# A change to a kernel

A Trainium2 kernel in raw Bass. Each change is traced through the code before it is run; then its result is given, and at the end why.

## The inputs

From the reference program:

~~~python
kernel_name = 'mk_seq_postln_d1_jaxref_r8_6379e1'
_drawn_inputs = setup_inputs
def setup_inputs(seed: int=0):
    np.random.seed(seed)
    _w = jnp.asarray
    def _L0_attn_setup():
        import jax, jax.numpy as jnp
        import numpy as np
        B, S, D_MODEL = (4, 256, 128)
        NUM_HEADS, HEAD_DIM = (16, 64)
        EPS = 1e-06
        key = jax.random.key(seed)
        ks = jax.random.split(key, 6)
        hd = NUM_HEADS * HEAD_DIM
        scale_in = 1.0 / np.sqrt(D_MODEL)
        scale_hd = 1.0 / np.sqrt(hd)
        return {'x': jax.random.normal(ks[0], (B, S, D_MODEL), dtype=jnp.float32), 'w_q': jax.random.normal(ks[1], (D_MODEL, hd), dtype=jnp.float32) * scale_in, 'w_k': jax.random.normal(ks[2], (D_MODEL, hd), dtype=jnp.float32) * scale_in, 'w_v': jax.random.normal(ks[3], (D_MODEL, hd), dtype=jnp.float32) * scale_in, 'w_proj': jax.random.normal(ks[4], (hd, D_MODEL), dtype=jnp.float32) * scale_hd, 'b_proj': jax.random.normal(ks[5], (D_MODEL,), dtype=jnp.float32) * 0.01, 'ln_gamma': jnp.ones((D_MODEL,), dtype=jnp.float32), 'ln_beta': jnp.zeros((D_MODEL,), dtype=jnp.float32)}
    _L0_attn_in = _L0_attn_setup()
    def _L0_ffn_setup():
        import jax, jax.numpy as jnp
        import numpy as np
        DIM = 128
        HIDDEN = 384
        SCALE = 1.0 / 127.0
        def _dequant(w_int, dtype):
            return w_int.astype(dtype) * jnp.asarray(SCALE, dtype)
        key = jax.random.key(seed)
        k_x, k_g, k_u, k_d = jax.random.split(key, 4)
        x = jax.random.normal(k_x, (4, 256, DIM), dtype=jnp.float32)
        w_gate = jax.random.randint(k_g, (HIDDEN, DIM), -127, 128, dtype=jnp.int32)
        w_up = jax.random.randint(k_u, (HIDDEN, DIM), -127, 128, dtype=jnp.int32)
        w_down = jax.random.randint(k_d, (DIM, HIDDEN), -127, 128, dtype=jnp.int32)
        return {'x': x, 'w_gate': w_gate, 'w_up': w_up, 'w_down': w_down}
    _L0_ffn_in = _L0_ffn_setup()
    _d = {'L0_attn_x': _L0_attn_in['x'], 'L0_attn_w_q': _L0_attn_in['w_q'], 'L0_attn_w_k': _L0_attn_in['w_k'], 'L0_attn_w_v': _L0_attn_in['w_v'], 'L0_attn_w_proj': _L0_attn_in['w_proj'], 'L0_attn_b_proj': _L0_attn_in['b_proj'], 'L0_attn_ln_gamma': _L0_attn_in['ln_gamma'], 'L0_attn_ln_beta': _L0_attn_in['ln_beta'], 'L0_ffn_w_gate': _L0_ffn_in['w_gate'], 'L0_ffn_w_up': _L0_ffn_in['w_up'], 'L0_ffn_w_down': _L0_ffn_in['w_down']}
    _x0 = _d['L0_attn_x']
    _d['L0_attn_x'] = jax.random.normal(jax.random.fold_in(jax.random.key(seed), 1), (4, 1024, 128), dtype=_x0.dtype)
    del _x0
    return _d
def setup_inputs(seed=0):
    import zlib
    import numpy as np
    out = dict(_drawn_inputs(seed))
    spreads = {'L0_attn_ln_gamma': (1.0, 0.2), 'L0_attn_ln_beta': (0.0, 0.1)}
    factors = {'L0_attn_b_proj': 6.191}
    for name, (base, spread) in spreads.items():
        noise = np.random.default_rng([zlib.crc32(name.encode()), seed]).standard_normal(out[name].shape)
        drawn = base * np.exp(spread * noise) if base else spread * noise
        out[name] = jnp.asarray(drawn.astype(out[name].dtype))
    for name, factor in factors.items():
        out[name] = (out[name] * factor).astype(out[name].dtype)
    return out
~~~

## The kernel

This version passes the check below. Parts that the changes do not touch are left out, as marked.

~~~python
from contextlib import ExitStack
import concourse.bass as bass
from concourse import mybir
F32 = mybir.dt.float32
F16 = mybir.dt.float16
I32 = mybir.dt.int32
ALU = mybir.AluOpType
ACT = mybir.ActivationFunctionType
AX_X = mybir.AxisListType.X
ROWS = (slice(0, 64), slice(64, 128))
def attention_ffn_program(nc, x, w_q, w_k, w_v, w_proj, b_proj, ln_gamma, ln_beta, w_gate, w_up, w_down, out):
    B, S, D = x.shape
    HD = w_q.shape[1]
    HIDDEN = w_gate.shape[0]
    DH = 64
    T = B * S
    TILES = T // 128
    KT = S // 128
    PB = HD // 128
    PAIRS = B * PB
    HB = HIDDEN // 128
    GROUP = 512
    GT = GROUP // 128
    GROUPS = T // GROUP
    RING = 4
    W_SCALE = 64.0
    Q_SCALE = DH ** -0.5 / W_SCALE
    MAXJ = 2 * KT * 2
    assert D == 128 and S == 1024 and DH * 2 == 128 and PB == 8
    with ExitStack() as ctx:
        def sb(name, shape, dt):
            return ctx.enter_context(nc.sbuf_tensor(name, shape, dt))
        def sem(name):
            return ctx.enter_context(nc.semaphore(name))
# ... lines 35 to 38 left out
        wp_all = sb("wp_all", [128, PB, D], F32)
        x_slot = sb("x_slot", [128, 2, S], F16)
        w_slot = [sb(f"w_slot{s}", [128, 6, 128], F16) for s in range(2)]
        wp_slot = [sb(f"wp_slot{s}", [128, D], F32) for s in range(2)]
        q_hh = [[sb(f"q_hh{s}{h}", [128, S], F16) for h in range(2)] for s in range(2)]
        q_lm = [[sb(f"q_lm{s}{h}", [128, S], F16) for h in range(2)] for s in range(2)]
        k_hl = [[sb(f"k_hl{s}{h}", [128, S], F16) for h in range(2)] for s in range(2)]
        k_h1 = [[sb(f"k_h1{s}{h}", [128, S], F16) for h in range(2)] for s in range(2)]
        v_slot = [sb(f"v_slot{s}", [128, KT, 128], F32) for s in range(2)]
        probs = sb("probs", [128, RING, 2, S], F32)
        prob_sum = [sb(f"prob_sum{s}", [128, 2, S], F32) for s in range(2)]
        o_raw = sb("o_raw", [128, S], F32)
        o_norm = sb("o_norm", [128, S], F32)
        row_sum = sb("row_sum", [128, S], F32)
        row_inv = sb("row_inv", [128, S], F32)
        tile_max = sb("tile_max", [128, MAXJ // 2, 2], F32)
        max16 = sb("max16", [128, MAXJ // 2], F16)
        max_rows = sb("max_rows", [MAXJ // 2, 128], F16)
# ... lines 57 to 68 left out
        ffn_f = [stage[:, 3 * HD + (3 + k) * HIDDEN:3 * HD + (4 + k) * HIDDEN] for k in range(3)]
        x1_buf = [stage[:, s * GROUP:(s + 1) * GROUP] for s in range(2)]
        x1_t = [stage[:, (2 + s) * GROUP:(3 + s) * GROUP] for s in range(2)]
        sil = stage[:, 4 * GROUP:(4 + HB) * GROUP]
        h_buf = stage[:, (4 + HB) * GROUP:(4 + 2 * HB) * GROUP]
        t_buf, r1_buf, r2_buf, out_buf = ([m[:, s * GROUP:(s + 1) * GROUP] for s in range(2)]
                                          for m in (o_raw, o_norm, row_sum, row_inv))
        parts = [[sb(f"parts{k}{s}", [128, GT, 6], F32) for s in range(2)] for k in range(3)]
        mean_var = [[sb(f"mean_var{k}{s}", [128, GT, 2], F32) for s in range(2)] for k in range(3)]
        rstd = [[sb(f"rstd{k}{s}", [128, GT], F32) for s in range(2)] for k in range(3)]
        minus_half = sb("minus_half", [128, GT], F32)
        EPS = (1e-6, 1e-5, 1e-5)
        eps_tile = [sb(f"eps_tile{k}", [128, GT], F32) for k in range(3)]
        ps = ctx.enter_context(nc.psum_tensor("ps", [128, 4096], F32))
        score_ps = [ps[:, h * S:(h + 1) * S] for h in range(2)]
        o_ps = ps[:, 2048:3072]
# ... lines 85 to 107 left out
        wp_here = [sem(f"wp_here{s}") for s in range(2)]
# ... lines 109 to 119 left out
        v_kept = sem("v_kept")
# ... lines 121 to 124 left out
        m_rows = sem("m_rows")
# ... lines 126 to 129 left out
        o_kept = sem("o_kept")
        sum_spread = sem("sum_spread")
        sum_kept = sem("sum_kept")
        inverted = sem("inverted")
        o_normed = sem("o_normed")
        projected = sem("projected")
        y_added = sem("y_added")
# ... lines 137 to 150 left out
        downed = sem("downed")
        r2_ready = sem("r2_ready")
        out_ready = sem("out_ready")
        stored = [sem(f"stored{s}") for s in range(2)]
        NSUM = 2 * (KT - 1)
        LAST = PAIRS - 1
        MAX_TILES = (1, 1, 1, 1, 2)
        PROJECT_O_AT = (5, 4)
        O_TILES = 22
        block = ctx.enter_context(nc.Block())
        class Pair:
            def __init__(self, eng, i, off):
                self.eng, self.i, self.off, self.kept = eng, i, off, {}
            def times(self, n, more=0):
                if isinstance(self.i, int):
                    return (2 * self.i + self.off) * n + more
                if n not in self.kept:
                    self.kept[n] = self.eng.snap(self.i * (2 * n))
                return self.kept[n] + (self.off * n + more)
            def second(self, n, more=0):
                if isinstance(self.i, int):
                    return (2 * self.i + self.off) // 2 * n + more
                key = ("half", n)
                if key not in self.kept:
                    self.kept[key] = self.eng.snap(self.i * n)
                return self.kept[key] + (self.off // 2 * n + more)
            def batch(self, n, more=0):
                if isinstance(self.i, int):
                    return (2 * self.i + self.off) // PB * n + more
                return self.eng.snap((self.i + self.off // 2) // (PB // 2) * n + more)
            def step(self, by):
                other = Pair(self.eng, self.i, self.off + by)
                other.kept = self.kept
                return other
            def batch_cols(self):
                if isinstance(self.i, int):
                    b = (2 * self.i + self.off) // PB
                    return slice(b * S, (b + 1) * S)
                assert self.off in (0, 1)
                return bass.ds(self.eng.snap(self.i // (PB // 2) * S), S)
            def cols(self):
                if isinstance(self.i, int):
                    g = 2 * self.i + self.off
                    return slice(g * GROUP, (g + 1) * GROUP)
                return bass.ds(self.times(GROUP), GROUP)
            @property
            def early(self):
                return isinstance(self.i, int) and 2 * self.i + self.off < 2
            @property
            def parity(self):
                return self.off % 2
        def over_pairs(eng, pair):
            for k in range(3):
                pair(Pair(eng, k // 2, k % 2), k == 0, False)
            with eng.Fori(1, (PAIRS - 2) // 2) as i:
                kept = {}
                for off in (1, 2):
                    this = Pair(eng, i, off)
                    this.kept = kept
                    pair(this, False, False)
            pair(Pair(eng, LAST // 2, LAST % 2), False, True)
        def over_groups(eng, first_norm, second_norm, third_norm):
            def step(i, off, ahead):
                kept = {}
                for work, by in ((first_norm, 2), (second_norm, 1), (third_norm, 0)):
                    if work and by <= ahead:
                        g = Pair(eng, i, off + by)
                        g.kept = kept
                        work(g)
            if first_norm:
                first_norm(Pair(eng, 0, 0))
                first_norm(Pair(eng, 0, 1))
            if second_norm:
                second_norm(Pair(eng, 0, 0))
            step(0, 0, 2)
            step(0, 1, 2)
            with eng.Fori(1, GROUPS // 2 - 1) as i:
                step(i, 0, 2)
                step(i, 1, 2)
            step(GROUPS // 2 - 1, 0, 1)
            step(GROUPS // 2 - 1, 1, 0)
# ... lines 232 to 235 left out
        def _(sp):
            for b in range(B):
                sp.dma_start(x_tok[:, b * S:(b + 1) * S].rearrange("p (t d) -> p t d", d=D), x_t[b])\
                  .then_inc(x_loaded[b], 16)
            sp.wait_ge(w_high, 3)
            sp.wait_ge(w_low, 3)
            sp.dma_start(w_slot[0][:, :, :], w_split[:, 0, :, :]).then_inc(w_here[0], 16)
            sp.wait_ge(x_high, 1)
            sp.wait_ge(x_low, 1)
            sp.dma_start(x_slot[:, :, :], x_split[:, 0, :, :]).then_inc(x_here, 16)
            sp.wait_ge(wp_loaded, 16)
            sp.wait_ge(x_high, B)
            sp.wait_ge(x_low, B)
            def batch(b, first, last):
                n0 = b * PB if isinstance(b, int) else sp.snap(b * PB)
                for j in range(PB):
                    s = j % 2
                    if not (last and j == PB - 1):
                        if not (first and j == 0):
                            sp.wait_ge(v_proj, n0 + j)
                        sp.dma_start(w_slot[1 - s][:, :, :], w_split[:, (j + 1) % PB, :, :])\
                          .then_inc(w_here[1 - s], 16)
                    if not (first and j < 2):
                        sp.wait_ge(projected, n0 + (j - 1))
                    sp.dma_start(wp_slot[s][:, :], wp_all[:, j, :]).then_inc(wp_here[s], 16)
                    if j == PB - 1 and not last:
                        sp.wait_ge(v_proj, n0 + PB)
                        sp.dma_start(x_slot[:, :, :], x_split[:, bass.ds(b + 1, 1), :, :]
                                     .rearrange("p a l n -> p (a l) n")).then_inc(x_here, 16)
                    sp.wait_ge(m_rows, n0 + (j + 1))
                    if first and j < 2:
                        sp.wait_ge(padded, 8)
                    for h in range(2):
                        row = first_row[h]
                        sp.dma_start(q_lm[s][h][row:row + 1, :].rearrange("a (t n) -> a t n", n=128),
                                     max_rows[KT * h:KT * (h + 1), :])\
                          .then_inc(m_here[s], 16)
            batch(0, True, False)
            with sp.Fori(1, B - 1) as b:
                batch(b, False, False)
            batch(B - 1, False, True)
            with sp.Fori(0, GROUPS // 2) as i:
                for s in range(2):
                    sp.wait_ge(out_ready, i * 2 + (s + 1))
                    sp.dma_start(out_g[bass.ds(i * 2 + s, 1), :, :, :].rearrange("a p t d -> p (a t) d"),
                                 out_buf[s].rearrange("p (t d) -> p t d", d=D)).then_inc(stored[s], 16)
            for s in range(2):
                sp.wait_ge(stored[s], 16 * (GROUPS // 2))
        @block.gpsimd
        def _(pool):
            for k, m in enumerate((ident, neg_ident)):
                pool.memset(m[:, :], 0.0).then_inc(made, 1)
                pool.wait_ge(made, 2 * k + 1)
                pool.affine_select(out=m[:, :], in_=m[:, :], compare_op=ALU.not_equal, fill=-1.0 if k else 1.0,
                                   base=0, pattern=[[-1, 128]], channel_multiplier=1).then_inc(made, 1)
            pool.memset(ones64[:, :], 1.0).then_inc(consts, 1)
            pool.memset(minus_half[:, :], -0.5).then_inc(consts, 1)
            for k in range(3):
                pool.memset(eps_tile[k][:, :], EPS[k]).then_inc(consts, 1)
            pool.wait_ge(vec_loaded, 48)
            for b in range(B):
                cols = slice(b * S, (b + 1) * S)
                tiles = x_tok[:, cols].rearrange("p (t d) -> p t d", d=D)
                over = [128, KT, D]
                pool.wait_ge(x_loaded[b], 16)
                pool.tensor_tensor(y_tok[:, cols].rearrange("p (t d) -> p t d", d=D), tiles,
                                   b_all[:, :].unsqueeze(1).to_broadcast(over), ALU.add).then_inc(y_begun, 1)
                pool.wait_ge(x_turned, b + 1)
                pool.wait_ge(y_begun, 2 * b + 1)
                pool.tensor_tensor(tiles, tiles, beta_all[:, :].unsqueeze(1).to_broadcast(over), ALU.add)\
                    .then_inc(y_begun, 1)
            def pair(p, first, last):
                tot = prob_sum[p.parity]
                for kt in range(1, KT):
                    for h in range(2):
                        pool.wait_ge(exped, p.times(2 * KT, 2 * kt + h + 1))
                        if kt == 1 and not first:
                            pool.wait_ge(sum_spread, p.times(1, -1))
                        if kt == 1:
                            a = probs[:, 0, h, :]
                        else:
                            pool.wait_ge(summed, p.times(NSUM, 2 * (kt - 2) + h + 1))
                            a = tot[:, h, :]
                        pool.tensor_tensor(tot[:, h, :], a, probs[:, kt % RING, h, :], ALU.add).then_inc(summed, 1)
            over_pairs(pool, pair)
            pool.wait_ge(consts, 5)
            def rstd_of(g, k, joined, done):
                s = g.parity
                pool.wait_ge(joined, g.times(1, 1))
                pool.tensor_tensor(rstd[k][s][:, :], mean_var[k][s][:, :, 1], eps_tile[k][:, :], ALU.add)\
                    .then_inc(eps_added[k], 1)
                pool.wait_ge(eps_added[k], g.times(1, 1))
                pool.tensor_tensor(rstd[k][s][:, :], rstd[k][s][:, :], minus_half[:, :], ALU.pow).then_inc(done, 1)
            def first_norm(g):
                rstd_of(g, 0, norm_stats[0], rstd_done[0])
                s = g.parity
                pool.wait_ge(t_ready, g.times(1, 1))
                tiles = t_buf[s].rearrange("p (t d) -> p t d", d=D)
                pool.tensor_tensor(tiles, tiles, gamma_all[:, :].unsqueeze(1).to_broadcast([128, GT, D]), ALU.mult)\
                    .then_inc(gamma_done, 1)
                pool.wait_ge(gamma_done, g.times(1, 1))
                pool.tensor_tensor(r1_buf[s], t_buf[s], x_tok[:, g.cols()], ALU.add).then_inc(r1_ready, 1)
            def second_norm(g):
                rstd_of(g, 1, norm_stats[1], rstd_done[1])
            def third_norm(g):
                rstd_of(g, 2, norm_stats[2], rstd_done[2])
            over_groups(pool, first_norm, second_norm, third_norm)
        @block.scalar
        def _(act):
# ... lines 345 to 365 left out
            def keep_q(n):
                act.wait_ge(q_proj, n.times(1, 1))
                for h in range(2):
                    act.activation(q_hh[n.parity][h][ROWS[h], :], side[ROWS[h], :], ACT.Copy, scale=Q_SCALE)\
                       .then_inc(q_high, 1)
            def keep_k(n):
                act.wait_ge(k_proj, n.times(1, 1))
                for h in range(2):
                    act.activation(k_h1[n.parity][h][ROWS[h], :], side[ROWS[h], :], ACT.Copy, scale=1 / W_SCALE)\
                       .then_inc(k_high, 1)
            def keep_v(n):
                act.wait_ge(v_proj, n.times(1, 1))
                act.activation(v_slot[n.parity][:, :, :], side.rearrange("p (t n) -> p t n", n=128), ACT.Copy,
                               scale=1 / W_SCALE).then_inc(v_kept, 1)
            def keep_max_rows(n, first=False):
                act.wait_ge(m_turned, n.times(1, 1))
                if not first:
                    before = n.step(-1)
                    act.wait_ge(m_here[before.parity], before.second(32, 32))
                act.activation(max_rows[:, :], side[0:MAXJ // 2, 0:128], ACT.Copy).then_inc(m_rows, 1)
            def exp(p, kt, h, first):
                j = 2 * kt + h
                act.wait_ge(scores, p.times(2 * KT, j + 1))
                if kt >= RING:
                    act.wait_ge(weighed, p.times(KT, kt - RING + 1))
                    act.wait_ge(summed, p.times(NSUM, 2 * max(kt - RING - 1, 0) + h + 1))
                elif not first:
                    act.wait_ge(weighed, p.times(KT, kt - RING + 1))
                    act.wait_ge(summed, p.times(NSUM, 2 * (kt - RING) + h + 1))
                act.activation(probs[:, kt % RING, h, :], score_ps[h], ACT.Exp).then_inc(exped, 1)
            def keep_o(q, first):
                act.wait_ge(weighed, q.times(KT, KT))
                if not first:
                    act.wait_ge(o_normed, q.times(1))
                act.activation(o_raw[:, :], o_ps, ACT.Copy).then_inc(o_kept, 1)
            def keep_sum(q, first):
                act.wait_ge(sum_spread, q.times(1, 1))
                if not first:
                    act.wait_ge(inverted, q.times(KT))
                act.activation(row_sum[:, :], side, ACT.Copy).then_inc(sum_kept, 1)
            start = Pair(act, 0, 0)
            keep_q(start)
            keep_k(start)
            keep_v(start)
            keep_max_rows(start, True)
            def pair(p, first, last):
                n, q = p.step(1), p.step(-1)
                for kt in range(KT):
                    exp(p, kt, 0, first)
                    if kt == 0 and not last:
                        keep_q(n)
                    if kt == 1 and not last:
                        keep_v(n)
                    if kt == KT - 1 and not last:
                        keep_max_rows(n)
                    exp(p, kt, 1, first)
                    if kt == 0:
                        if not first:
                            keep_o(q, False)
                        if not last:
                            keep_k(n)
                    if kt == 1 and not first:
                        keep_sum(q, False)
            over_pairs(act, pair)
            end = Pair(act, LAST // 2, LAST % 2)
            keep_o(end, False)
            keep_sum(end, False)
            def turn_kept(g):
                act.wait_ge(x1_turned, g.times(1, 1))
                act.activation(x1_t[g.parity], turn_ps, ACT.Copy).then_inc(x1_t_kept, 1)
            def silu(g):
                act.wait_ge(gated, g.times(1, 1))
                act.wait_ge(h_ready, g.times(1))
                act.activation(sil, gate_ps, ACT.Silu).then_inc(silu_done, 1)
            over_groups(act, None, turn_kept, silu)
        @block.tensor
        def _(pe):
# ... lines 443 to 456 left out
            def project(n, k, done):
                w = w_slot[n.parity]
                for t, (wp, xp) in enumerate(((2 * k, 1), (2 * k + 1, 0), (2 * k, 0))):
                    for c in range(2):
                        mm = pe.matmul(side_bank[c], w[:, wp, :], x_slot[:, xp, c * 512:(c + 1) * 512],
                                       start=t == 0, stop=t == 2)
                mm.then_inc(done, 1)
            def project_q(n, first=False):
                pe.wait_ge(w_here[n.parity], n.second(16, 16))
                pe.wait_ge(x_here, n.batch(16, 16))
                if not first:
                    pe.wait_ge(m_rows, n.times(1))
                project(n, 0, q_proj)
            def project_k(n):
                pe.wait_ge(q_high, n.times(2, 2))
                pe.wait_ge(q_low, n.times(2, 2))
                project(n, 1, k_proj)
            def project_v(n):
                pe.wait_ge(k_high, n.times(2, 2))
                pe.wait_ge(k_low, n.times(2, 2))
                w = w_slot[n.parity]
                for t in range(KT):
                    for i, (wp, xp) in enumerate(((4, 1), (5, 0), (4, 0))):
                        mm = pe.matmul(side[:, t * 128:(t + 1) * 128], x_slot[:, xp, t * 128:(t + 1) * 128],
                                       w[:, wp, :], start=i == 0, stop=i == 2)
                mm.then_inc(v_proj, 1)
            def max_tiles(n, a, b):
                for c in range(a, b):
                    h, qt, half = c // (2 * KT), c // 2 % KT, c % 2
                    if c == 0:
                        pe.wait_ge(q_twin, n.times(2, 2))
                        pe.wait_ge(k_twin, n.times(2, 2))
                    if c >= 2:
                        pe.wait_ge(row_max, n.times(MAXJ, c - 1))
                    pe.matmul(side_bank[c % 2], q_hh[n.parity][h][:, qt * 128:(qt + 1) * 128],
                              k_hl[n.parity][h][:, half * 512:(half + 1) * 512], start=True, stop=True)\
                      .then_inc(max_scores, 1)
            def turn_max(n):
                pe.wait_ge(m_joined, n.times(1, 1))
                pe.matmul(side[0:MAXJ // 2, 0:128], max16[:, :], neg_ident[:, :], start=True, stop=True)\
                  .then_inc(m_turned, 1)
            def score_high(p, kt, h, first):
                j = 2 * kt + h
                if not (first and j < 2):
                    pe.wait_ge(exped, p.times(2 * KT, j - 1))
                s, keys = p.parity, slice(kt * 128, (kt + 1) * 128)
                for c in range(2):
                    pe.matmul(score_ps[h][:, c * 512:(c + 1) * 512], k_hl[s][h][:, keys],
                              q_hh[s][h][:, c * 512:(c + 1) * 512], start=True, stop=False)
            def score_low(p, kt, h):
                s, keys = p.parity, slice(kt * 128, (kt + 1) * 128)
                if kt == 0 and h == 0:
                    pe.wait_ge(m_here[s], p.second(32, 32))
                for c in range(2):
                    mm = pe.matmul(score_ps[h][:, c * 512:(c + 1) * 512], k_h1[s][h][:, keys],
                                   q_lm[s][h][:, c * 512:(c + 1) * 512], start=False, stop=True)
                mm.then_inc(scores, 1)
            def weigh(p, kt, first):
                pe.wait_ge(exped, p.times(2 * KT, 2 * kt + 2))
                if kt == 0:
                    pe.wait_ge(v_kept, p.times(1, 1))
                    if not first:
                        pe.wait_ge(o_kept, p.times(1))
                for c in range(2):
                    for h in range(2):
                        mm = pe.matmul(o_ps[ROWS[h], c * 512:(c + 1) * 512], v_slot[p.parity][:, kt, ROWS[h]],
                                       probs[:, kt % RING, h, c * 512:(c + 1) * 512],
                                       start=kt == 0, stop=kt == KT - 1)
                mm.then_inc(weighed, 1)
            def spread_sum(q, last):
                if not last:
                    pe.wait_ge(v_kept, q.times(1, 3))
                else:
                    pe.wait_ge(m_rows, PAIRS)
                pe.wait_ge(summed, q.times(NSUM, NSUM))
                for c in range(2):
                    for h in range(2):
                        mm = pe.matmul(side[ROWS[h], c * 512:(c + 1) * 512], ones64[:, :],
                                       prob_sum[q.parity][:, h, c * 512:(c + 1) * 512], start=True, stop=True)
                mm.then_inc(sum_spread, 1)
            def project_o(q):
                pe.wait_ge(o_normed, q.times(1, 1))
                pe.wait_ge(wp_here[q.parity], q.second(16, 16))
                for t in range(KT):
                    mm = pe.matmul(side[:, t * D:(t + 1) * D], o_norm[:, t * 128:(t + 1) * 128],
                                   wp_slot[q.parity][:, :], start=True, stop=True)
                mm.then_inc(projected, 1)
            start = Pair(pe, 0, 0)
            pe.wait_ge(ffn_kept, 3)
            project_q(start, True)
            project_k(start)
            project_v(start)
            pe.wait_ge(v_kept, 1)
            max_tiles(start, 0, MAXJ)
            turn_max(start)
            pe.wait_ge(padded, 8)
            pe.wait_ge(consts, 1)
            pe.wait_ge(q_low, 2)
            def pair(p, first, last):
                n, q = p.step(1), p.step(-1)
                c = 0
                for kt in range(KT):
                    score_high(p, kt, 0, first)
                    for point in range(5):
                        if point == 1:
                            score_low(p, kt, 0)
                        if point == 2:
                            score_high(p, kt, 1, first)
                        if point == 3:
                            score_low(p, kt, 1)
                        if point == 4:
                            if kt:
                                weigh(p, kt - 1, first)
                            elif not first:
                                weigh(q, KT - 1, False)
                        if kt == 0 and not last:
                            if point == 1:
                                project_q(n)
                            if point == 4:
                                project_k(n)
                        if kt == 1:
                            if point == 1 and not last:
                                project_v(n)
                            if point == 4 and not first:
                                spread_sum(q, last)
                        if (kt, point) == PROJECT_O_AT and not first:
                            if not last:
                                pe.wait_ge(row_max, n.times(MAXJ, c))
                            project_o(q)
                        if kt >= 2 and not last:
                            more = min(MAX_TILES[point], MAXJ - c)
                            if more:
                                if c == 0:
                                    if first:
                                        pe.wait_ge(v_kept, n.times(1, 1))
                                    else:
                                        pe.wait_ge(sum_kept, q.times(1, 1))
                                if not first and (kt, point) == PROJECT_O_AT:
                                    pe.wait_ge(y_added, q.times(1, 1))
                                max_tiles(n, c, c + more)
                                c += more
                        if kt == KT - 1 and point == 2 and not last:
                            turn_max(n)
            over_pairs(pe, pair)
            end = Pair(pe, LAST // 2, LAST % 2)
            weigh(end, KT - 1, False)
            pe.wait_ge(y_added, LAST)
            spread_sum(end, True)
            pe.wait_ge(sum_kept, LAST + 1)
            project_o(end)
            def turn(g):
                pe.wait_ge(x1_ready, g.times(1, 1))
                pe.wait_ge(x1_t_kept, g.times(1))
                for t in range(GT):
                    mm = pe.transpose(turn_ps[:, t * 128:(t + 1) * 128], x1_buf[g.parity][:, t * D:(t + 1) * D],
                                      ident[:, :])
                mm.then_inc(x1_turned, 1)
            def gate_up(g):
                pe.wait_ge(x1_t_kept, g.times(1, 1))
                pe.wait_ge(h_ready, g.times(1))
                for w_t, dst in ((wg_t, gate_ps), (wu_t, up_ps)):
                    for j in range(HB):
                        mm = pe.matmul(dst[:, j * GROUP:(j + 1) * GROUP], w_t[:, j, :], x1_t[g.parity],
                                       start=True, stop=True)
                mm.then_inc(gated, 1)
# ... lines 622 to 630 left out
            def second_norm(g):
                turn(g)
            def third_norm(g):
                gate_up(g)
                down(g)
# ... lines 636 to 638 left out
        def _(dve):
# ... lines 640 to 658 left out
            def part_q(n):
                s = n.parity
                dve.wait_ge(q_proj, n.times(1, 1))
                for h in range(2):
                    dve.wait_ge(q_high, n.times(2, h + 1))
                    dve.scalar_tensor_tensor(out=q_lm[s][h][ROWS[h], :], in0=side[ROWS[h], :], scalar=Q_SCALE,
                                             in1=q_hh[s][h][ROWS[h], :], op0=ALU.mult, op1=ALU.subtract)\
                       .then_inc(q_low, 1)
                for h in range(2):
                    dve.tensor_copy(q_hh[s][h][ROWS[1 - h], :], q_hh[s][h][ROWS[h], :]).then_inc(q_twin, 1)
            def part_k(n):
                s = n.parity
                dve.wait_ge(k_proj, n.times(1, 1))
                for h in range(2):
                    dve.wait_ge(k_high, n.times(2, h + 1))
                    dve.scalar_tensor_tensor(out=k_hl[s][h][ROWS[1 - h], :], in0=side[ROWS[h], :],
                                             scalar=1 / W_SCALE, in1=k_h1[s][h][ROWS[h], :], op0=ALU.mult,
                                             op1=ALU.subtract).then_inc(k_low, 1)
                for h in range(2):
                    dve.tensor_copy(k_hl[s][h][ROWS[h], :], k_h1[s][h][ROWS[h], :]).then_inc(k_twin, 1)
            def max_tile(n, c):
                dve.wait_ge(max_scores, n.times(MAXJ, c + 1))
                dve.tensor_reduce(tile_max[:, c // 2, c % 2:c % 2 + 1], side_bank[c % 2], AX_X, ALU.max)\
                   .then_inc(row_max, 1)
            def join_max(n, first=False):
                dve.wait_ge(row_max, n.times(MAXJ, MAXJ))
                if not first:
                    dve.wait_ge(m_turned, n.times(1))
                dve.tensor_tensor(max16[:, :], tile_max[:, :, 0], tile_max[:, :, 1], ALU.max).then_inc(m_joined, 1)
            def invert(q, part):
                dve.wait_ge(sum_kept, q.times(1, 1))
                cols = slice(part * (S // KT), (part + 1) * (S // KT))
                dve.reciprocal(row_inv[:, cols], row_sum[:, cols]).then_inc(inverted, 1)
            def norm_o(q, first):
                dve.wait_ge(inverted, q.times(KT, KT))
                dve.wait_ge(o_kept, q.times(1, 1))
                if not first:
                    dve.wait_ge(projected, q.times(1))
                dve.tensor_tensor(o_norm[:, :], o_raw[:, :], row_inv[:, :], ALU.mult).then_inc(o_normed, 1)
            def add_y(q, first):
                dve.wait_ge(projected, q.times(1, 1))
                y = y_tok[:, q.batch_cols()]
                dve.tensor_tensor(y, side, y, ALU.add).then_inc(y_added, 1)
            start = Pair(dve, 0, 0)
            part_q(start)
            part_k(start)
            for c in range(MAXJ):
                max_tile(start, c)
            join_max(start, True)
            dve.wait_ge(y_begun, 2 * B)
            def pair(p, first, last):
                n, q = p.step(1), p.step(-1)
                if not last:
                    part_q(n)
                    part_k(n)
                for c in range(MAXJ):
                    if not last:
                        max_tile(n, c)
                    if not first:
                        if c % 2 and c < 2 * KT:
                            invert(q, c // 2)
                        if c == 2 * KT - 1:
                            norm_o(q, False)
                        if c == O_TILES - 1:
                            add_y(q, False)
                if not last:
                    join_max(n)
            over_pairs(dve, pair)
            end = Pair(dve, LAST // 2, LAST % 2)
            for part in range(KT):
                invert(end, part)
            norm_o(end, False)
            add_y(end, False)
            dve.wait_ge(y_added, PAIRS)
            def stats_of(g, k, tiles):
                s = g.parity
                for t in range(GT):
                    dve.bn_stats(parts[k][s][:, t, :], tiles[:, t, :]).then_inc(norm_parts[k], 1)
                for t in range(GT):
                    if t == 0:
                        dve.wait_ge(norm_parts[k], g.times(GT, GT))
                        dve.sem_inc(parts_seen, 1)
                    last = dve.bn_aggr(mean_var[k][s][:, t, :], parts[k][s][:, t, :])
                last.then_inc(norm_stats[k], 1)
            def apply(g, k, dst, tiles, done):
                s = g.parity
                dve.wait_ge(rstd_done[k], g.times(1, 1))
                for t in range(GT):
                    last = dve.tensor_scalar(dst[:, t * D:(t + 1) * D], tiles[:, t, :], mean_var[k][s][:, t, 0:1],
                                             rstd[k][s][:, t:t + 1], ALU.subtract, ALU.mult)
                last.then_inc(done, 1)
            def split_tiles(a):
                return a.rearrange("p (t d) -> p t d", d=D)
            def first_norm(g):
                y = split_tiles(y_tok[:, g.cols()])
                stats_of(g, 0, y)
                apply(g, 0, t_buf[g.parity], y, t_ready)
            def second_norm(g):
                dve.wait_ge(r1_ready, g.times(1, 1))
                r1 = split_tiles(r1_buf[g.parity])
                stats_of(g, 1, r1)
                apply(g, 1, x1_buf[g.parity], r1, x1_ready)
# ... lines 761 to 774 left out
_INS = ['L0_attn_x', 'L0_attn_w_q', 'L0_attn_w_k', 'L0_attn_w_v', 'L0_attn_w_proj', 'L0_attn_b_proj',
        'L0_attn_ln_gamma', 'L0_attn_ln_beta', 'L0_ffn_w_gate', 'L0_ffn_w_up', 'L0_ffn_w_down']
_OUTS = [((4, 1024, 128), 'float32')]
def kernel(**inputs):
# ... lines 779 to 784 left out
    for name in _INS:
        a = _np.ascontiguousarray(inputs[name])
        arrays[f"in_{name}_dram"] = a
        args.append(nc.dram_tensor(f"in_{name}_dram", a.shape, _mybir.dt.from_np(a.dtype), kind="ExternalInput").ap())
    for i, (shape, dtype) in enumerate(_OUTS):
        dt = _mybir.dt.from_np(_np.dtype(dtype))
        args.append(nc.dram_tensor(f"out_{i}_dram", shape, dt, kind="ExternalOutput").ap())
# ... lines 792 to 795 left out
~~~

## The check

Each version is built for the chip and then run in the instruction-level simulator with its race detector on. The run must end, and the outputs must be finite and agree with the reference within bounds. A version can fail by a data race, a semaphore race, a deadlock, NaN or inf, wrong values, a read of memory that it has not written, or a refusal by the build. The simulator fills memory that was never written with NaN and refuses most reads of bytes that still belong to an earlier tile.

## Change 1, to the kernel above

~~~diff
--- before.py
+++ after.py
@@ -47,7 +47,7 @@
         v_slot = [sb(f"v_slot{s}", [128, KT, 128], F32) for s in range(2)]
         probs = sb("probs", [128, RING, 2, S], F32)
         prob_sum = [sb(f"prob_sum{s}", [128, 2, S], F32) for s in range(2)]
-        o_raw = sb("o_raw", [128, S], F32)
+        o_raw = [sb(f"o_raw{s}", [128, S], F32) for s in range(2)]
         o_norm = sb("o_norm", [128, S], F32)
         row_sum = sb("row_sum", [128, S], F32)
         row_inv = sb("row_inv", [128, S], F32)
@@ -72,7 +72,7 @@
         sil = stage[:, 4 * GROUP:(4 + HB) * GROUP]
         h_buf = stage[:, (4 + HB) * GROUP:(4 + 2 * HB) * GROUP]
         t_buf, r1_buf, r2_buf, out_buf = ([m[:, s * GROUP:(s + 1) * GROUP] for s in range(2)]
-                                          for m in (o_raw, o_norm, row_sum, row_inv))
+                                          for m in (o_raw[0], o_norm, row_sum, row_inv))
         parts = [[sb(f"parts{k}{s}", [128, GT, 6], F32) for s in range(2)] for k in range(3)]
         mean_var = [[sb(f"mean_var{k}{s}", [128, GT, 2], F32) for s in range(2)] for k in range(3)]
         rstd = [[sb(f"rstd{k}{s}", [128, GT], F32) for s in range(2)] for k in range(3)]
@@ -154,9 +154,11 @@
         stored = [sem(f"stored{s}") for s in range(2)]
         NSUM = 2 * (KT - 1)
         LAST = PAIRS - 1
-        MAX_TILES = (1, 1, 1, 1, 2)
-        PROJECT_O_AT = (5, 4)
-        O_TILES = 22
+        MAX_TILES = {2: (0, 0, 0, 1, 2), 3: (1, 1, 1, 2, 2), 4: (1, 1, 0, 0, 2), 5: (1, 1, 1, 2, 2),
+                     6: (1, 1, 1, 2, 2), 7: (1, 1, 1, 1, 0)}
+        O_AT = (4, 3)
+        O_TILES = 12
+        assert sum(map(sum, MAX_TILES.values())) == MAXJ
         block = ctx.enter_context(nc.Block())
         class Pair:
             def __init__(self, eng, i, off):
@@ -186,8 +188,7 @@
                 if isinstance(self.i, int):
                     b = (2 * self.i + self.off) // PB
                     return slice(b * S, (b + 1) * S)
-                assert self.off in (0, 1)
-                return bass.ds(self.eng.snap(self.i // (PB // 2) * S), S)
+                return bass.ds(self.eng.snap((self.i + self.off // 2) // (PB // 2) * S), S)
             def cols(self):
                 if isinstance(self.i, int):
                     g = 2 * self.i + self.off
@@ -201,14 +202,14 @@
                 return self.off % 2
         def over_pairs(eng, pair):
             for k in range(3):
-                pair(Pair(eng, k // 2, k % 2), k == 0, False)
+                pair(Pair(eng, k // 2, k % 2), k, False)
             with eng.Fori(1, (PAIRS - 2) // 2) as i:
                 kept = {}
                 for off in (1, 2):
                     this = Pair(eng, i, off)
                     this.kept = kept
-                    pair(this, False, False)
-            pair(Pair(eng, LAST // 2, LAST % 2), False, True)
+                    pair(this, 2, False)
+            pair(Pair(eng, LAST // 2, LAST % 2), 2, True)
         def over_groups(eng, first_norm, second_norm, third_norm):
             def step(i, off, ahead):
                 kept = {}
@@ -304,12 +305,19 @@
                 pool.wait_ge(y_begun, 2 * b + 1)
                 pool.tensor_tensor(tiles, tiles, beta_all[:, :].unsqueeze(1).to_broadcast(over), ALU.add)\
                     .then_inc(y_begun, 1)
-            def pair(p, first, last):
+            def norm_o(r, first):
+                pool.wait_ge(inverted, r.times(KT, KT))
+                pool.wait_ge(o_kept, r.times(1, 1))
+                if not first:
+                    pool.wait_ge(projected, r.times(1))
+                pool.tensor_tensor(o_norm[:, :], o_raw[r.parity][:, :], row_inv[:, :], ALU.mult)\
+                    .then_inc(o_normed, 1)
+            def pair(p, behind, last):
                 tot = prob_sum[p.parity]
                 for kt in range(1, KT):
                     for h in range(2):
                         pool.wait_ge(exped, p.times(2 * KT, 2 * kt + h + 1))
-                        if kt == 1 and not first:
+                        if kt == 1 and behind == 2:
                             pool.wait_ge(sum_spread, p.times(1, -1))
                         if kt == 1:
                             a = probs[:, 0, h, :]
@@ -317,7 +325,11 @@
                             pool.wait_ge(summed, p.times(NSUM, 2 * (kt - 2) + h + 1))
                             a = tot[:, h, :]
                         pool.tensor_tensor(tot[:, h, :], a, probs[:, kt % RING, h, :], ALU.add).then_inc(summed, 1)
+                    if kt == 2 and behind == 2:
+                        norm_o(p.step(-2), False)
             over_pairs(pool, pair)
+            norm_o(Pair(pool, LAST // 2, LAST % 2 - 1), False)
+            norm_o(Pair(pool, LAST // 2, LAST % 2), False)
             pool.wait_ge(consts, 5)
             def rstd_of(g, k, joined, done):
                 s = g.parity
@@ -396,8 +408,8 @@
             def keep_o(q, first):
                 act.wait_ge(weighed, q.times(KT, KT))
                 if not first:
-                    act.wait_ge(o_normed, q.times(1))
-                act.activation(o_raw[:, :], o_ps, ACT.Copy).then_inc(o_kept, 1)
+                    act.wait_ge(o_normed, q.times(1, -1))
+                act.activation(o_raw[q.parity][:, :], o_ps, ACT.Copy).then_inc(o_kept, 1)
             def keep_sum(q, first):
                 act.wait_ge(sum_spread, q.times(1, 1))
                 if not first:
@@ -408,24 +420,24 @@
             keep_k(start)
             keep_v(start)
             keep_max_rows(start, True)
-            def pair(p, first, last):
+            def pair(p, behind, last):
                 n, q = p.step(1), p.step(-1)
+                first = behind == 0
+                if not last:
+                    keep_q(n)
+                if behind:
+                    keep_o(q, behind == 1)
                 for kt in range(KT):
                     exp(p, kt, 0, first)
+                    if kt == 2 and behind:
+                        keep_sum(q, behind == 1)
+                    exp(p, kt, 1, first)
                     if kt == 0 and not last:
-                        keep_q(n)
+                        keep_k(n)
                     if kt == 1 and not last:
                         keep_v(n)
-                    if kt == KT - 1 and not last:
-                        keep_max_rows(n)
-                    exp(p, kt, 1, first)
-                    if kt == 0:
-                        if not first:
-                            keep_o(q, False)
-                        if not last:
-                            keep_k(n)
-                    if kt == 1 and not first:
-                        keep_sum(q, False)
+                if not last:
+                    keep_max_rows(n)
             over_pairs(act, pair)
             end = Pair(act, LAST // 2, LAST % 2)
             keep_o(end, False)
@@ -523,11 +535,7 @@
                                        probs[:, kt % RING, h, c * 512:(c + 1) * 512],
                                        start=kt == 0, stop=kt == KT - 1)
                 mm.then_inc(weighed, 1)
-            def spread_sum(q, last):
-                if not last:
-                    pe.wait_ge(v_kept, q.times(1, 3))
-                else:
-                    pe.wait_ge(m_rows, PAIRS)
+            def spread_sum(q):
                 pe.wait_ge(summed, q.times(NSUM, NSUM))
                 for c in range(2):
                     for h in range(2):
@@ -552,11 +560,23 @@
             pe.wait_ge(padded, 8)
             pe.wait_ge(consts, 1)
             pe.wait_ge(q_low, 2)
-            def pair(p, first, last):
-                n, q = p.step(1), p.step(-1)
+            def pair(p, behind, last):
+                n, q, r = p.step(1), p.step(-1), p.step(-2)
+                first = behind == 0
                 c = 0
                 for kt in range(KT):
                     score_high(p, kt, 0, first)
+                    if kt == 0:
+                        score_high(p, kt, 1, first)
+                        if not last:
+                            project_q(n)
+                        if behind:
+                            weigh(q, KT - 1, behind == 1)
+                        score_low(p, kt, 0)
+                        score_low(p, kt, 1)
+                        if not last:
+                            project_k(n)
+                        continue
                     for point in range(5):
                         if point == 1:
                             score_low(p, kt, 0)
@@ -565,43 +585,40 @@
                         if point == 3:
                             score_low(p, kt, 1)
                         if point == 4:
-                            if kt:
-                                weigh(p, kt - 1, first)
-                            elif not first:
-                                weigh(q, KT - 1, False)
-                        if kt == 0 and not last:
-                            if point == 1:
-                                project_q(n)
-                            if point == 4:
-                                project_k(n)
-                        if kt == 1:
-                            if point == 1 and not last:
+                            weigh(p, kt - 1, first)
+                            if kt == 1 and not last:
                                 project_v(n)
-                            if point == 4 and not first:
-                                spread_sum(q, last)
-                        if (kt, point) == PROJECT_O_AT and not first:
-                            if not last:
+                            if kt == KT - 1 and not last:
+                                turn_max(n)
+                        if kt == 2 and point == 1:
+                            if last:
+                                pe.wait_ge(m_rows, PAIRS)
+                            else:
+                                pe.wait_ge(v_kept, n.times(1, 1))
+                            if behind:
+                                spread_sum(q)
+                        if (kt, point) == O_AT and behind == 2:
+                            if last:
+                                pe.wait_ge(sum_kept, q.times(1, 1))
+                            else:
                                 pe.wait_ge(row_max, n.times(MAXJ, c))
-                            project_o(q)
-                        if kt >= 2 and not last:
-                            more = min(MAX_TILES[point], MAXJ - c)
-                            if more:
-                                if c == 0:
-                                    if first:
-                                        pe.wait_ge(v_kept, n.times(1, 1))
-                                    else:
-                                        pe.wait_ge(sum_kept, q.times(1, 1))
-                                if not first and (kt, point) == PROJECT_O_AT:
-                                    pe.wait_ge(y_added, q.times(1, 1))
-                                max_tiles(n, c, c + more)
-                                c += more
-                        if kt == KT - 1 and point == 2 and not last:
-                            turn_max(n)
+                            project_o(r)
+                        more = MAX_TILES[kt][point] if kt >= 2 and not last else 0
+                        if more:
+                            if c == 0 and behind:
+                                pe.wait_ge(sum_kept, q.times(1, 1))
+                            if c == O_TILES and behind == 2:
+                                pe.wait_ge(y_added, r.times(1, 1))
+                            max_tiles(n, c, c + more)
+                            c += more
             over_pairs(pe, pair)
             end = Pair(pe, LAST // 2, LAST % 2)
+            before = end.step(-1)
             weigh(end, KT - 1, False)
+            pe.wait_ge(y_added, LAST - 1)
+            project_o(before)
             pe.wait_ge(y_added, LAST)
-            spread_sum(end, True)
+            spread_sum(end)
             pe.wait_ge(sum_kept, LAST + 1)
             project_o(end)
             def turn(g):
@@ -685,17 +702,13 @@
                 if not first:
                     dve.wait_ge(m_turned, n.times(1))
                 dve.tensor_tensor(max16[:, :], tile_max[:, :, 0], tile_max[:, :, 1], ALU.max).then_inc(m_joined, 1)
-            def invert(q, part):
+            def invert(q, part, first=False):
                 dve.wait_ge(sum_kept, q.times(1, 1))
+                if part == 0 and not first:
+                    dve.wait_ge(o_normed, q.times(1))
                 cols = slice(part * (S // KT), (part + 1) * (S // KT))
                 dve.reciprocal(row_inv[:, cols], row_sum[:, cols]).then_inc(inverted, 1)
-            def norm_o(q, first):
-                dve.wait_ge(inverted, q.times(KT, KT))
-                dve.wait_ge(o_kept, q.times(1, 1))
-                if not first:
-                    dve.wait_ge(projected, q.times(1))
-                dve.tensor_tensor(o_norm[:, :], o_raw[:, :], row_inv[:, :], ALU.mult).then_inc(o_normed, 1)
-            def add_y(q, first):
+            def add_y(q):
                 dve.wait_ge(projected, q.times(1, 1))
                 y = y_tok[:, q.batch_cols()]
                 dve.tensor_tensor(y, side, y, ALU.add).then_inc(y_added, 1)
@@ -706,29 +719,28 @@
                 max_tile(start, c)
             join_max(start, True)
             dve.wait_ge(y_begun, 2 * B)
-            def pair(p, first, last):
-                n, q = p.step(1), p.step(-1)
-                if not last:
-                    part_q(n)
-                    part_k(n)
+            def pair(p, behind, last):
+                n, r = p.step(1), p.step(-2)
+                for part in range(KT):
+                    if behind == 2:
+                        invert(r, part, False)
+                    if part == 2 and not last:
+                        part_q(n)
+                    if part == 4 and not last:
+                        part_k(n)
                 for c in range(MAXJ):
+                    if c == O_TILES and behind == 2:
+                        add_y(r)
                     if not last:
                         max_tile(n, c)
-                    if not first:
-                        if c % 2 and c < 2 * KT:
-                            invert(q, c // 2)
-                        if c == 2 * KT - 1:
-                            norm_o(q, False)
-                        if c == O_TILES - 1:
-                            add_y(q, False)
                 if not last:
                     join_max(n)
             over_pairs(dve, pair)
             end = Pair(dve, LAST // 2, LAST % 2)
-            for part in range(KT):
-                invert(end, part)
-            norm_o(end, False)
-            add_y(end, False)
+            for q in (end.step(-1), end):
+                for part in range(KT):
+                    invert(q, part)
+                add_y(q)
             dve.wait_ge(y_added, PAIRS)
             def stats_of(g, k, tiles):
                 s = g.parity
~~~

### Trace

**Step 1. Hunks in order.**
- `o_raw` becomes two [128, S] F32 buffers, 4 KiB more per partition. `t_buf` now uses `o_raw[0]`.
- `MAX_TILES` becomes a table per kt. `O_AT = (4, 3)` and `O_TILES = 12` are set.
- `batch_cols` takes negative offsets.
- `over_pairs` passes `behind` as 0, 1 or 2 in place of `first`.
- Pool gains `norm_o` (writes `o_norm`, increments `o_normed`), called at kt 2 for pair p-2.
- ACT: `keep_o` waits `o_normed` one lower and writes `o_raw[parity]`. The `keep_*` calls move.
- PE: `spread_sum` loses its waits, kt 0 gets its own order, spread moves to (2, 1), `project_o` works on r = p-2 at (4, 3), and the tail finishes two pairs.
- DVE: `invert` gains an `o_normed` wait, `norm_o` leaves, and `invert` and `add_y` work on r.
- No hunk alters the `sp` program.

**Step 2. Constants.** KT = 8, MAXJ = 32, PB = 8, PAIRS = 32, LAST = 31, NSUM = 14. Tile sums: kt 2 gives 3, kt 3 gives 7 (10), kt 4 gives 4 (14), kt 5 gives 7 (21), kt 6 gives 7 (28), kt 7 gives 4 (32). The assertion holds. Before (4, 3), c is 10+1+1 = 12, equal to `O_TILES`.

**Step 3. Space.** Growth is 4 KiB. The declarations of `stage`, `x_tok`, `y_tok`, `x_split` and others are left out, so no total can be formed.

**Step 4. Are Pool's new operands legal?** `o_norm`, `o_raw` and `row_inv` are all SBUF tensors. The Trainium skill ("PSUM — Partial Sum Buffer") bars GpSimd from PSUM, and none is touched here. `add_y`, which reads `side`, stays on DVE.

**Step 5. Offsets.** In the Fori, p = 2i+1 has off = 1, so r has off = -1: parity is 1, `second(16, 16)` gives 16i - 16 + 16 = 16i, and pair 2i-1 needs 16(i-1)+16 = 16i. `batch_cols` for off -1 uses (i-1)//4, which is (2i-1)//8. Both agree.

**Step 6. Pair 0.** PE issues both `score_high` calls, then `project_q(1)` waiting `m_rows` 1, which ACT raises in the prologue's `keep_max_rows`. ACT opens with `keep_q(1)` on `q_proj` 2. PE goes on to `score_low(0, 0, 0)`, waiting `m_here[0]` at 32. SP at j = 0 skips the `projected` wait (`if not (first and j < 2)`), waits `m_rows` 1, and issues two DMAs of 16 each. This is met. `project_k(1)` waits `q_low` 4; DVE at behind 0 skips inverts and does `part_q(1)`. At (2, 1) PE waits `v_kept` 2, raised by `keep_v(1)` after exp(0, 1, 1). Max tiles and `turn_max(1)` finish, and `m_rows` reaches 2.

**Step 7. Is side overwritten while read?** In pair 1, `project_q(2)` waits `m_rows` 2, so `turn_max(1)` output has been read. `project_k` waits both readers of q, `project_v` both readers of k, spread waits `v_kept`, the first max tile waits `sum_kept`. Each reader of `side` is thus counted before the next writer.

**Step 8. Pair 1, behind 1.** SP at j = 1 again skips `projected` and raises `m_here[1]` to 32 after `m_rows` 2. PE runs `weigh(0, 7)` and ACT `keep_o(0)` on `weighed` 8. `score_low(1, 0, 0)` passes. `weigh(1, 0)` needs `o_kept` 1, given by `keep_o(0)`. `spread_sum(0)` follows `summed` 14; `keep_sum(0, True)` needs only `sum_spread` 1. No `project_o` is issued, since `behind == 2` is false. `m_rows` becomes 3 at the end. So `projected` is still 0 after pair 1.

**Step 9. Pair 2, the first with behind 2. Does SP deliver `m_here` for it?** PE at kt 0 issues `score_high` twice, `project_q(3)`, `weigh(1, 7)`, then `score_low(2, 0, 0)`, which does

`pe.wait_ge(m_here[s], p.second(32, 32))`

with s = 0 and second = 1*32+32 = 64. Until now `m_here[0]` holds 32. The other 32 come from SP at j = 2, whose unchanged order is: wait `v_proj` 2 and load `w_slot[1]`; then, since first and j < 2 is false,

`sp.wait_ge(projected, n0 + (j - 1))`

which is `projected` >= 1; then the `wp_slot[0]` DMA; then `m_rows` 3; then the two `max_rows` DMAs. `project_q(3)` itself is reachable: `w_here[1]` is raised to 32 by the load placed before the `projected` wait.

Who raises `projected`? The printed increment is in `project_o`. Its first call now is `project_o(r)` with r = 0, under `(kt, point) == O_AT and behind == 2`: pair 2, kt 4, point 3. That stands behind `score_low(2, 0, 0)` on the same PE stream, and the PE sequence does not pass a semaphore wait to reach later matmuls. In the old order, `project_o(0)` ran in pair 1 at (5, 4), one pair ahead of SP's wait.

The cycle is closed: PE waits for `m_here[0]` = 64, SP waits for `projected` = 1 before issuing those DMAs, and `projected` = 1 needs PE to pass that point. The omitted PE lines 622 to 630 lie after the pair loop, so they cannot feed it.

**Step 10. What the others do then.** ACT passes `keep_q(3)` and `keep_o(1)`, then stops in exp(2, 0, 0) on `scores` 33. Pool stops on `exped` 35. DVE does inverts 0 to 2 of pair 0 and `part_q(3)`, then stops in `part_k(3)` on `k_proj` 4. None can raise `projected` or `m_here`.

**Step 11. Remaining places, briefly.** `row_inv` reuse: `invert` part 0 waits `o_normed` r, covering Pool's read for r-1. `row_sum` reuse: `keep_sum(q)` waits `inverted` 8q. `o_raw[parity]` reuse: `keep_o(q)` waits `o_normed` q-1, covering q-2. `o_norm` reuse: Pool waits `projected` r. `v_slot` reuse: `v_proj` follows `weigh(q, 7)` on PE, and the skill's tensor engine page says matmuls complete in program order. No race appears in the part that runs before the stop.

**Step 12. Weighing.** The halt in step 9 depends on no timing: it is met on every schedule in pair 2. A space refusal would come earlier but cannot be established from the printed lines. The forecast is a deadlock between the sync queue and the tensor queue.

Verdict before the run: it deadlocks (chance of passing: 2 in 100).

### Result

The version deadlocked.

~~~text
DeadlockException: Deadlock detected!
simulate(): machine quiescent with 13 timeline(s) still parked — deadlock:
  Core 0: PE waits for SP, SP waits for PE.
  The program has branches, so an instruction said to be still to come may never run.
  Core 0: PE is stuck at I-2229 (Matmult, kernel.py:523): m_here0 (Sem125) is 32 and must be >= 64. SP I-83 (DMACopy, kernel.py:271) would add 16, but comes 1 instruction after I-81, where SP is stuck; 21 more instructions would add to it.
  Core 0: SP is stuck at I-81 (DMACopy, kernel.py:261): projected (Sem151) is 0 and must be >= 1. PE I-2365 (Matmult, kernel.py:549) would add 1, but comes 107 instructions after I-2229, where PE is stuck; 5 more instructions would add to it.
  Core 0: DVE is stuck at I-3842 (EventSemaphore, just before kernel.py:691): k_proj (Sem128) is 3 and must be >= 4. PE I-2240 (Matmult, kernel.py:473) would add 1, but comes 10 instructions after I-2229, where PE is stuck; 2 more instructions would add to it.
  Core 0: PL is stuck at I-415 (EventSemaphore, just before kernel.py:327): exped (Sem143) is 32 and must be >= 35. ACT I-1046 (Activation, kernel.py:407) would add 1, but comes 1 instruction after I-1045, where ACT is stuck; 63 more inst
~~~

## Trying a fix

Step 9 found this: PE at I-2229 lacks `m_here0` 64, and SP at I-81 lacks `projected` 1. With `project_o(r)` two pairs behind, SP must deliver the row DMAs, and the next batch's `x_slot`, before waiting for `projected`; moving the `wp_slot` load last supplies both.

~~~diff
--- before.py
+++ after.py
@@ -257,7 +257,4 @@
                         sp.dma_start(w_slot[1 - s][:, :, :], w_split[:, (j + 1) % PB, :, :])\
                           .then_inc(w_here[1 - s], 16)
-                    if not (first and j < 2):
-                        sp.wait_ge(projected, n0 + (j - 1))
-                    sp.dma_start(wp_slot[s][:, :], wp_all[:, j, :]).then_inc(wp_here[s], 16)
                     if j == PB - 1 and not last:
                         sp.wait_ge(v_proj, n0 + PB)
@@ -272,4 +269,7 @@
                                      max_rows[KT * h:KT * (h + 1), :])\
                           .then_inc(m_here[s], 16)
+                    if not (first and j < 2):
+                        sp.wait_ge(projected, n0 + (j - 1))
+                    sp.dma_start(wp_slot[s][:, :], wp_all[:, j, :]).then_inc(wp_here[s], 16)
             batch(0, True, False)
             with sp.Fori(1, B - 1) as b:
~~~

For pair g, SP now feeds `score_low` before waiting for `projected` g-1, which PE raises later in that pair. The weights loaded then are first used in pair g+2 or the tail, and `wp_slot` keeps its reuse guard. The counts of `wp_here` and `m_here` are unchanged, and no space is added. The tail's `o_normed`, `inverted` and `y_added` counts also close. A fault in the unreached steady state or omitted lines is the remaining risk. Chance of passing: 90 in 100.

The patched version passed the check.

The run confirms that the moved lines end the wait of PE and SP on each other and that the later pairs and the tail finish with outputs within bounds; the patched version was not run on a chip. The patch cures the fault. It keeps all of change 1, and gives up only that the first two `wp_slot` loads could be issued before SP's waits on `m_rows` and `padded` and before the row DMAs of their pairs. The hunks of change 1 passed together, so none is proven alone.

## Why change 1 failed

Each queue is held at its own wait, so nothing behind an unmet wait can help to meet it; this comes from the code and the message. Before the change, `project_o(0)` ran in pair 1, one pair ahead of the PE wait that needs SP's next rows, and that protected SP's order. The Trainium skill's page on debugging hangs lists unsatisfiable semaphore waits as a cause of hangs, so a chip would hang too (not run).

The trace in hindsight. The forecast was right, and step 9 decided it. Step 10 gives "DVE does inverts 0 to 2 of pair 0 and `part_q(3)`, then stops in `part_k(3)`"; `part_k` comes at part 4 after that part's `invert`, so inverts 0 to 4 precede the stop. Step 1 says that `spread_sum` loses its waits; it loses only those on `v_kept` and `m_rows`, which the caller now does in another form, and it keeps `pe.wait_ge(summed, q.times(NSUM, NSUM))`. Step 3 left the space total open because declarations are left out; the build of the failing version settles that doubt. The pass of the patched version bears out step 11 for the pairs that the failing version never reached.

To carry over. When a change delays work on one queue, find each unchanged wait on another queue that counts that work, and check that nothing queued behind that wait is needed before the delayed work is issued.
